# A change to a kernel

A Trainium2 kernel in raw Bass. Each change is traced through the code before it is run; then its result is given, and at the end why.

## The kernel

This version passes the check below. Parts that the changes do not touch are left out, as marked.

~~~python
import numpy as np
import math
import concourse.bass as bass
from concourse import mybir
from contextlib import ExitStack
F32, BF16, I32, U32 = mybir.dt.float32, mybir.dt.bfloat16, mybir.dt.int32, mybir.dt.uint32
F32R = mybir.dt.float32r
ALU, ACT, AX = mybir.AluOpType, mybir.ActivationFunctionType, mybir.AxisListType
P = 128
L, D, H, DH = 1024, 256, 16, 16
DC = D // P
G = 4
HALF = 512
KC = L // P
UPB = H // G
STEPS = (L // HALF) * KC
SPB = UPB * STEPS
LEAD = STEPS + 6
NPART, NTERM = 2, 3
Q_RUNS, K_RUNS = ((0, 0, 1), (1, 0, 2)), ((0, 0, 2), (2, 0, 1))
ROWS = NTERM * DH
# ... lines 22 to 24 left out
STACK_DMAS = 2 * (len(Q_RUNS) + len(K_RUNS))
FIRST_STACK_DMAS = 2 * NTERM * G
UNREAD = 19
NSTK = 3
NBR, NAR, NPR = 3, 2, 3
VW = DH + 1
PV_LAG = 2
TOP12 = -4096
EPS = 1e-5
NE, HID, NG, TOPK = 32, 128, 2, 2
# ... lines 35 to 42 left out
    at, out = 0, {}
# ... lines 44 to 55 left out
def schedule(nb):
    b_jobs, a_jobs = {}, {}
    put = lambda jobs, t, *job: jobs.setdefault(t, []).append(job)
    for b in range(nb):
# ... lines 60 to 87 stand in the diff
                  rank_sums=50, choices=52, table=53, E=55)
        rate = 2
# ... lines 90 to 99 stand in the diff
NSET = 7
SPILL = 3 * P
# ... lines 102 to 110 stand in the diff
NSP = 2 * NY
DEN_AT, NORM_AT, O_AT, SCALE_AT, T_AT, L_AT, TOP_AT, R_AT = 2, 10, 15, 26, 27, 31, 36, 44
OWNER_AT, LIST_AT, MARK_AT, STAGE_AT, W1_AT = (58, 94), (51, 80), 41, 33, 98
TABLE_STEPS, TABLE_RATE = 30, (6, 2)
FIRST_AT, LAST_AT, ADD_LAG = 9, 7, 4
AHEAD = 8
NGU, HT_LAG, DOWN_LAG = 3, 2, 3
# ... lines 118 to 126 left out
def program(nc, nb, dram, cols, width):
    b_jobs, a_jobs = schedule(nb)
# ... lines 129 to 139 left out
    b_no, a_no, nb_all, na_all = {}, {}, 0, 0
# ... lines 141 to 156 left out
    with ExitStack() as ctx:
        ps = lambda name, shape: ctx.enter_context(nc.psum_tensor(name, shape, F32))
        sem = lambda name: ctx.enter_context(nc.semaphore(name))
        class Region:
            def __init__(self, at, end):
                self.at, self.end = at, end
            def tensor(self, name, shape, dt=F32):
                t = nc.alloc_sbuf_tensor_at(name + "_sb", shape, dt, offset=self.at)
                self.at += -(-math.prod(shape[1:]) * (2 if dt == BF16 else 4) // 32) * 32
                assert self.at <= self.end, (name, self.at, self.end)
                return t
        kept = Region(SBUF_FROM, SBUF_TO)
        sb = kept.tensor
# ... lines 170 to 178 left out
        early_row = sb("early_row", [2, P], I32)
        WGU, WD, WE = NE * DC * 2 * HID, D, NE // WCHUNK
        w0_at = kept.at
        w1_at = w0_at + 4 * (WGU + (NE + WE) * WD) + 576
# ... lines 183 to 195 stand in the diff
        assert w0.at == w0_at + 4 * (WGU + WE * WD)
        q_stack[0], k_stack[0] = sb("q_stack0", [P, PAIRS_U, L]), sb("k_stack0", [P, PAIRS_U, L])
        o_feat, v_sb = [None] * 2, [None] * 2
        o_feat[0] = sb("o_feat0", [P, DC, L])
        v_sb[0] = sb("v_sb0", [P, KC * H * VW + DH])
        w1 = Region(w1_at, t_at)
        sb = w1.tensor
# ... lines 203 to 207 left out
        v_sb[1] = sb("v_sb1", [P, KC * H * VW + DH])
# ... lines 209 to 221 left out
        router = sb("router", [P, DC, NG * NE])
# ... lines 223 to 227 left out
        sb = attn.tensor
# ... lines 229 to 237 left out
        exps = shifted
# ... lines 239 to 245 stand in the diff
        ps_b = [ps(f"ps_b{i}", [P, HALF]) for i in range(NBR)]
        ps_o = ps("ps_o", [P, HALF])
# ... lines 248 to 257 left out
        def a_place(n):
            if n < a_lone:
# ... lines 260 to 265 stand in the diff
        s_set, s_ones = sem("constants_made"), sem("ones_made")
        s_bfill, s_bdrain = sem("b_filled"), sem("b_drained")
        s_afill, s_adrain = sem("a_filled"), sem("a_drained")
        s_pv, s_ocp = sem("pv_done"), sem("o_copied")
        s_den = sem("den_moved")
        s_oraw = sem("o_raw_out")
        s_swap, s_parts = sem("swapped_in"), sem("parts_out")
        s_pool, s_mask = sem("pool_step"), sem("upper_parts_made")
        s_stack = [sem(f"stack_in{i}") for i in range(NSTK)]
# ... lines 275 to 281 left out
        s_stage, s_marked = [sem(f"stage_in{i}") for i in range(2)], sem("stage_marked")
        s_list = [sem(f"rows_listed{i}") for i in range(2)]
        s_table, s_owner = sem("table_step"), sem("owners_made")
        consts = keep["consts"]
        last_use = lambda b: max(slot for slot, which, t in uses if which and t // KC == b)
        scale_at = lambda b: last_use(b) + ADD_LAG + 5
# ... lines 288 to 295 stand in the diff
            pool_order.append((SPB * b + (57 if b < nb - 1 else SPB), "bias_y", (b,)))
            if b < nb - 1:
                pool_order.append((SPB * (b + 1) + 11, "norm_o", (b,)))
                pool_order.append((chain_at(nb, b)["choose"], "choose", (b,)))
                pool_order.append((chain_at(nb, b)["rank_sums"], "rank_sums", (b,)))
                for t in range(KC):
                    pool_order.append((list_at(nb, b, t)[0], "list", (b, t)))
        pool_order.sort(key=lambda x: x[0])
# ... lines 304 to 310 stand in the diff
            if n == 0:
                eng.wait_ge(s_low, 2)
            else:
                eng.wait_ge(s_pool, split_done(n))
        listed_before = lambda b, t: 16 * (LISTS * (b * KC // 2 + (t // 2 if b < nb - 2 else 0)) + (TOPK * (t // 2) if b == nb - 2 else 0))
        stack_full = lambda u: 16 * (STACK_DMAS * (u // NSTK + 1) + (FIRST_STACK_DMAS - STACK_DMAS if u % NSTK == 0 else 0))
# ... lines 317 to 321 left out
                eng.wait_ge(s_swap, 16 * 2 * (2 * n + which - 1))
# ... lines 323 to 355 stand in the diff
                f, swapped, part = feat[which], swapped_of(0, 0, which), parts[which]
                for h in range(2):
                    half = slice(h * HALF, (h + 1) * HALF)
                    vec.wait_ge(s_bdrain, b_no["QK"[which], 0, 0, 2 * h + 1] + 1)
# ... lines 360 to 444 left out
        def attention_sync(sp):
            sp.dma_start(bias[:], dram["bias"][:]).then_inc(s_wq, 16)
            sp.dma_start(w_q[:], dram["w_q"][:]).then_inc(s_wq, 16)
            first_x(sp, 1)
            first_x(sp, 3)
            for dst, src in ((trig[:], "trig"), (consts[:], "consts"), (w_v[:], "w_v"), (w_o[:], "w_o"), (bo_row[:], "bo_row"),
# ... lines 451 to 457 stand in the diff
                    wait_split(sp, b * DC + c - 1)
                for lo, hi in ((0, P // 2), (P // 2, 0)):
                    sp.dma_start(swapped_of(b, c, which)[lo:lo + P // 2, :], feat[which][hi:hi + P // 2, :]).then_inc(s_swap, 16)
            def first_swap():
                for which in range(2):
                    for h in range(2):
                        half = slice(h * HALF, (h + 1) * HALF)
                        sp.wait_ge(s_bdrain, b_no["QK"[which], 0, 0, 2 * h + 1] + 1)
                        for lo, hi in ((0, P // 2), (P // 2, 0)):
                            sp.dma_start(swapped_of(0, 0, which)[lo:lo + P // 2, half],
                                         feat[which][hi:hi + P // 2, half]).then_inc(s_first_swap[which][h], 16)
# ... lines 469 to 478 stand in the diff
                first_part(sp, 0, 0, slice(6, 8))
# ... lines 480 to 517 left out
            def blank(i):
# ... lines 519 to 522 left out
                if at == 0:
                    spill = dram["rows"][g][NE * region(nb):, :].rearrange("(e r) w -> r e w", e=2)
# ... lines 525 to 533 stand in the diff
                    sp.wait_ge(s_bfill, b_no[("T", b - 1, KC // 2 - 1)] + 1)
# ... lines 535 to 541 left out
            def stage_in(b, t):
# ... lines 543 to 545 left out
                    sp.wait_ge(s_list[t % 2], listed_before(b, t))
# ... lines 547 to 553 stand in the diff
                    sp.wait_ge(s_bfill, b_no[("S", STEPS * (n_units - 2) - 1, heads_of(STEPS * (n_units - 2) - 1)[-1])] + 1)
                load_gate_up(sp, c)
            def first_down(c):
                if c < 4:
                    sp.wait_ge(s_bfill, b_no[("S", STEPS * (n_units - 1) - 1, heads_of(STEPS * (n_units - 1) - 1)[-1])] + 1)
# ... lines 559 to 569 left out
            for b in range(nb):
                for c in range(DC):
# ... lines 572 to 579 left out
                    for g in (2 * c, 2 * c + 1):
# ... lines 581 to 583 left out
                        else:
                            turns.append((t + 12, 0, first_stack, ()))
                turns.append((SPB * b + 54, 4, residual, (b,)))
                if b + 1 < nb:
# ... lines 588 to 594 stand in the diff
            for u in range(n_units):
                turns.append((STEPS * u - 3, 2, max_row, (u,)))
                if u + 1 < n_units:
                    turns.append((STEPS * (u + 1) + 2, 3, o_out, (sp, u)))
# ... lines 599 to 607 left out
        def attention_gpsimd(pool):
# ... lines 609 to 621 left out
            for _, name, args in pool_order:
                if name == "split" and args == (0, 0):
                    wait_split(pool, 0)
# ... lines 625 to 632 stand in the diff
                    pool.tensor_tensor(y[:, :, :], y[:, :, :], bo_row[:, :].unsqueeze(1).to_broadcast([P, KC, D]),
                                       ALU.add).then_inc(s_pool, 1)
                elif name == "norm_o":
                    norm_o(pool, *args)
# ... lines 637 to 654 left out
        def attention_scalar(act):
# ... lines 656 to 660 left out
            def arrived():
                filled[0] += 1
                act.wait_ge(s_bfill, filled[0])
# ... lines 664 to 686 stand in the diff
                if u:
                    act.wait_ge(s_mrow, 16 * 2 * NPART * u)
                act.activation(max_rows[:, :], src[0:G * KC * NPART, 0:P], ACT.Copy).then_inc(s_bdrain, 1)
            first_x(act, 0)
            first_x(act, 2)
            act.dma_start(w_k[:], dram["w_k"][:]).then_inc(s_wk, 16)
            for t in range(first, steps_end):
# ... lines 694 to 710 left out
                for name, *args in b_jobs.get(t, []):
                    if name in ("Q", "K"):
                        features("QK".index(name), *args)
                    elif name == "V":
                        values(*args)
                    elif name == "T":
                        columns(*args)
                    else:
                        maxima_rows(*args)
                for b in range(nb - 1):
                    at = chain_at(nb, b)
                    i, n = t - at["scale"], 1 if at["rate"] == 1 else 4
                    if 0 <= i < KC // n:
                        act.wait_ge(s_norm, NORM_STEPS * (b + 1))
                        for a in range(n * i, n * i + n):
                            act.activation(y[:, a, :], y[:, a, :], ACT.Identity, bias=shift[:, a:a + 1],
                                           scale=rstd[:, a:a + 1]).then_inc(s_scaled, 1)
                    if t == at["exp"]:
                        act.wait_ge(s_top, TOP_STEPS * (b + 1))
                        act.activation(exps[:, :], shifted[:, :], ACT.Exp).then_inc(s_eexp, 1)
        def attention_tensor(pe):
            b_next, a_next = [0], [0]
            def b_tile():
                n = b_next[0]
                b_next[0] += 1
                bank, b_last, a_last = b_place(n)
                if a_last is not None:
                    pe.wait_ge(s_adrain, a_last + 1)
                elif b_last >= 0:
                    pe.wait_ge(s_bdrain, b_last + 1)
                return bank
            def a_tile():
                n = a_next[0]
                a_next[0] += 1
                bank, last = a_place(n)
# ... lines 746 to 756 stand in the diff
                    pe.wait_ge(s_wk, 16)
                w = (w_q, w_k)[which]
                for dc in range(DC):
# ... lines 760 to 773 stand in the diff
                pe.wait_ge(s_scaled, KC * (b + 1))
                for a in range(2):
                    for dc in range(DC):
                        at = (a * DC + dc) * P
                        ins = pe.transpose(out[:, at:at + P], y[:, 2 * i + a, dc * P:(dc + 1) * P], con("ident"))
# ... lines 779 to 786 left out
            def project_out(b, i):
                out = a_tile()
                pe.wait_ge(s_pool, norm_o_done(b))
                for c in range(DC):
                    ins = pe.matmul(out[:, 0, 0:D], o_feat[b % 2][:, c, i * P:(i + 1) * P], w_o[:, c, :],
                                    start=c == 0, stop=c == DC - 1)
                ins.then_inc(s_afill, 1)
            def route(b, i):
                out = a_tile()
# ... lines 796 to 802 stand in the diff
                out = a_tile()
                pe.wait_ge(s_route, ROUTE_STEPS * (b + 1))
                for half, lhs in enumerate((ones_bf, tri_bf)):
                    for kk in range(TOPK):
                        ins = pe.matmul(out[:, half, :], lhs[:, :], hot[kk][:, :, :, :].rearrange("p g t e -> p (g t e)"),
# ... lines 808 to 825 left out
            def score(ta, side, kh, out):
# ... lines 827 to 831 left out
                ins = pe.matmul(out[:, kh, :], q_stack[u % NSTK][lo:lo + ROWS, jj, qt * P:(qt + 1) * P].bitcast(F32R),
                                k_stack[u % NSTK][lo:lo + ROWS, jj, kh * HALF:(kh + 1) * HALF].bitcast(F32R),
                                start=True, stop=True)
                if kh == 1:
                    ins.then_inc(s_afill, 1)
            def pv(t, lo, hi):
                u, s = divmod(t, STEPS)
                b, g = divmod(u, UPB)
                kc = s % KC
# ... lines 841 to 847 stand in the diff
                for j in range(G):
                    at = (kc * H + g * G + j) * VW
                    ins = pe.matmul(ps_o[32 * j:32 * j + 32, lo:hi], v[:, at:at + 32], probs[t % NPR][:, j, lo:hi],
# ... lines 851 to 853 left out
            for t in range(first, steps_end):
# ... lines 855 to 858 left out
                for k in range(2):
# ... lines 860 to 865 left out
                    if 0 <= t - PV_LAG < n_steps:
                        if in_a and 0 < (t - PV_LAG) % KC < KC - 1 and not b_jobs.get(t) and not a_jobs.get(t):
                            pv(t - PV_LAG, k * HALF // 2, (k + 1) * HALF // 2)
# ... lines 869 to 876 stand in the diff
                        columns(*args)
                    else:
                        maxima_rows(*args)
                if k_step(0, 0) <= t < k_step(0, 0) + UNREAD or (-LEAD <= t < 0 and t not in b_jobs):
# ... lines 881 to 890 left out
        def attention_vector(vec):
# ... lines 892 to 910 left out
            def take_early():
                src = arrived()
                vec.tensor_copy(early_row[:, :], src[0:2, 0, 0:P]).then_inc(s_adrain, 1)
            def split_max(u):
                vec.wait_ge(s_adrain, a_no[("A", STEPS * (u + 1) - 1)] + 2)
                if u:
                    vec.wait_ge(s_bfill, b_no[("M", u - 1)] + 1)
                vec.tensor_scalar(max_parts[:, :, 0, :].bitcast(I32), maxima[u % 2][:, :, :].bitcast(I32), TOP12, None,
                                  ALU.bitwise_and).then_inc(s_max, 1)
                vec.wait_ge(s_max, MAX_STEPS * u + 1)
# ... lines 921 to 929 stand in the diff
                yield 6
            def norm(b):
                at = NORM_STEPS * b
                for i in range(KC):
                    vec.wait_ge(s_adrain, a_no[("O", b, i)] + 1)
                    vec.bn_stats(stats[:, i, :], y[:, i, :]).then_inc(s_norm, 1)
                    yield 5
                vec.wait_ge(s_norm, at + KC)
                for i in range(KC):
                    vec.bn_aggr(mean_var[:, i, :], stats[:, i, :]).then_inc(s_norm, 1)
                    yield 1
                vec.wait_ge(s_norm, at + 2 * KC)
                yield from inverse_root(vec, s_norm, at + 2 * KC, mean_var[:, :, 1], rstd, half_var, newton)
                vec.wait_ge(s_norm, at + 2 * KC + 12)
                vec.scalar_tensor_tensor(shift[:, :], mean_var[:, :, 0], -1.0, rstd[:, :], ALU.mult, ALU.mult).then_inc(s_norm, 1)
                yield 1
            def top2(b):
                n = KC * NG
                at = TOP_STEPS * b
# ... lines 949 to 959 stand in the diff
                vec.tensor_tensor(shifted[:, n * NE:], top_val[:, :, 1], top_val[:, :, 0], ALU.subtract).then_inc(s_top, 1)
                yield 1
            def route(b):
                n = KC * NG
                at = ROUTE_STEPS * b
                vec.wait_ge(s_eexp, b + 1)
                vec.tensor_reduce(denom[:, :], exps[:, 0:n * NE].rearrange("p (a e) -> p a e", e=NE), AX.X, ALU.add).then_inc(s_route, 1)
                yield 6
                vec.wait_ge(s_route, at + 1)
                vec.reciprocal(denom[:, :], denom[:, :]).then_inc(s_route, 1)
                yield 1
            def marks(b):
                half = slice(b % 2 * KC, (b % 2 + 1) * KC)
                vec.wait_ge(s_route, ROUTE_STEPS * b + 6)
                for kk in range(TOPK):
                    vec.tensor_tensor(hot[kk][:, :, :, :],
                                      con("iota")[:, 0:NE].unsqueeze(1).unsqueeze(1).to_broadcast([P, NG, KC, NE]),
                                      keep["expert"][:, kk, :, half].unsqueeze(3).to_broadcast([P, NG, KC, NE]),
                                      ALU.is_equal).then_inc(s_route, 1)
                    yield 6
            def ranks(b):
                at = RANK_STEPS * b
                vec.wait_ge(s_rank, at + 1)
                vec.wait_ge(s_adrain, a_no[("R", b)] + 1)
                vec.tensor_tensor_scan(incl[:, :], scan_bf[:, :], totals[:, :], 0.0, ALU.mult, ALU.add).then_inc(s_rank, 1)
                yield 6
# ... lines 986 to 989 left out
            def ranks_of_choices(b):
                at = RANK_STEPS * b
                half = slice(b % 2 * KC, (b % 2 + 1) * KC)
                rr = rank_of[:, :].rearrange("p (g t e) -> p g t e", g=NG, t=KC)
                ii = incl[:, :].rearrange("p (g t e) -> p g t e", g=NG, t=KC)
                vec.wait_ge(s_rank, at + 8)
                vec.tensor_reduce(keep["rank"][:, 0, :, half], ii, AX.X, ALU.add).then_inc(s_rank, 1)
                yield 6
                vec.tensor_reduce(keep["rank"][:, 1, :, half], rr, AX.X, ALU.add).then_inc(s_rank, 1)
                yield 6
                vec.wait_ge(s_rank, at + 10)
                if b >= 2:
                    for i in range(2):
                        vec.wait_ge(s_list[i], 16 * LISTS * KC // 2 * (b - 1))
                vec.scalar_tensor_tensor(listed[:, :, :, half], keep["expert"][:, :, :, half], float(region(nb)),
                                         keep["rank"][:, :, :, half], ALU.mult, ALU.add).then_inc(s_rank, 1)
# ... lines 1006 to 1033 stand in the diff
                    cost = next(chore[2], None)
# ... lines 1035 to 1041 stand in the diff
            by_batch = [keep["tag"][:, kk, :, 0].rearrange("p (b t) -> p b t", t=KC) for kk in range(TOPK)]
            for kk in range(TOPK):
# ... lines 1044 to 1075 left out
        sb = tiles.tensor
# ... lines 1077 to 1206 left out
        ps_h, ps_y, ps_id = ps_b[0], [ps_b[1], ps_o], ps_o
# ... lines 1208 to 1453 left out
        def finish_scalar(act):
# ... lines 1455 to 1467 left out
            def rows_out(m):
# ... lines 1469 to 1473 left out
                act.activation(y_rows[m % NY][:, :], y_bank(m)[:, 0:D], ACT.Copy).then_inc(s_yr, 1)
            def drains():
# ... lines 1476 to 1482 stand in the diff
                    yield DEN_AT + 3 + i
                    spread_inverse(act, b, range(4 * i + 1, 4 * i + 4, 2))
                for i in range(2):
                    yield SCALE_AT + i
                    act.wait_ge(s_norm, NORM_STEPS * nb)
                    for a in range(4 * i, 4 * i + 4):
                        act.activation(y[:, a, :], y[:, a, :], ACT.Identity, bias=shift[:, a:a + 1],
                                       scale=rstd[:, a:a + 1]).then_inc(s_scaled, 1)
# ... lines 1491 to 1523 left out
        def finish_tensor(pe):
# ... lines 1525 to 1568 left out
            def project_out(i):
                pe.wait_ge(s_norm2, 2 * DC)
                for c in range(DC):
                    ins = pe.matmul(ps_id[:, 0:D], o_feat[b % 2][:, c, i * P:(i + 1) * P], w_o[:, c, :],
                                    start=c == 0, stop=c == DC - 1)
                ins.then_inc(s_cfill, 1)
            def transpose_x1(i):
                pe.wait_ge(s_scaled, KC * b + 2 * (i + 1))
                for a in range(2):
                    for dc in range(DC):
                        at = (a * DC + dc) * P
                        ins = pe.transpose(ps_id[:, at:at + P], y[:, 2 * i + a, dc * P:(dc + 1) * P], con("ident"))
                ins.then_inc(s_cfill, 1)
# ... lines 1582 to 1588 stand in the diff
                pe.wait_ge(s_route, ROUTE_STEPS * nb)
                for kk in range(TOPK):
                    ins = pe.matmul(ps_id[:, :], (ones_bf, tri_bf)[i][:, :], hot[kk][:, :, :, :].rearrange("p g t e -> p (g t e)"),
                                    start=kk == 0, stop=kk == TOPK - 1)
                ins.then_inc(s_cfill, 1)
# ... lines 1594 to 1596 left out
            def cuts(g):
                pe.wait_ge(s_cuts, 3 * g + 3)
                for h in range(2):
                    ins = pe.matmul(ps_id[:, h * P:(h + 1) * P], ones[:, :], cuts_in[h][:, :], start=True, stop=True)
# ... lines 1601 to 1929 left out
    put = lambda name, v: out.__setitem__((slice(None), slice(cols[name][0], cols[name][0] + cols[name][1])), v)
# ... lines 1931 to 1965 left out
def build(nc, nb, a):
    tokens = nb * L
    cols, width = const_layout(nb)
    dram = dict(a)
    dram["parts"] = nc.dram_tensor("parts_dram", [nb * DC, 2, NPART, P, L], F32, kind="Internal").ap()
    dram["den"] = nc.dram_tensor("den_dram", [nb, H, L], F32, kind="Internal").ap()
    dram["inv"] = nc.dram_tensor("inv_dram", [nb, H, L], F32, kind="Internal").ap()
    dram["x1"] = nc.dram_tensor("x1_dram", [tokens, D], F32, kind="Internal").ap()
    dram["rows"] = [nc.dram_tensor(f"rows_dram{g}", [list_rows(nb), ROW], F32, kind="Internal").ap() for g in range(NG)]
    dram["y"] = [nc.dram_tensor(f"y_dram{g}", [tokens * TOPK + n_tiles(tokens) * P, D], F32, kind="Internal").ap() for g in range(NG)]
# ... lines 1976 to 1980 left out
    nb = arrays["x"].shape[0]
    nc = bacc.Bacc("TRN2", target_bir_lowering=False, num_devices=1)
    args = {name: nc.dram_tensor(name, v.shape, mybir.dt.from_np(v.dtype), kind="ExternalInput").ap()
            for name, v in arrays.items()}
# ... lines 1985 to 1987 left out
~~~

## The check

Each version is built for the chip and then run in the instruction-level simulator with its race detector on. The run must end, and the outputs must be finite and agree with the reference within bounds. A version can fail by a data race, a semaphore race, a deadlock, NaN or inf, wrong values, a read of memory that it has not written, or a refusal by the build. The simulator fills memory that was never written with NaN and refuses most reads of bytes that still belong to an earlier tile.

## Change 1, to the kernel above

~~~diff
--- before.py
+++ after.py
@@ -60,28 +60,38 @@
         start, end = SPB * b, SPB * (b + 1)
         for u in range(UPB):
             put(b_jobs, start + STEPS * u - 4, "M", UPB * b + u)
-        for c, at in enumerate((start - 56, start - 33 if b else start - 21)):
-            for q in range(QUARTERS):
-                put(b_jobs, at + q, "Q", b, c, q)
-                put(b_jobs, at + QUARTERS + q, "K", b, c, q)
-        for i in range(KC):
-            put(b_jobs, start - 7 + i, "V", b, i)
+        if b == 0:
+            for c, at in enumerate((start - 56, start - 21)):
+                for q in range(QUARTERS):
+                    put(b_jobs, at + q, "Q", b, c, q)
+                    put(b_jobs, at + QUARTERS + q, "K", b, c, q)
+            for i in range(KC):
+                put(b_jobs, start - 7 + i, "V", b, i)
+        else:
+            for c in range(DC):
+                for h in range(2):
+                    at = start + PHASE_AT[2 * c + h]
+                    put(b_jobs, at, "Q", b, c, h)
+                    put(b_jobs, at + 2, "K", b, c, h)
+                    if c == 1:
+                        put(b_jobs, at + 4, "V", b, 2 * h)
+                        put(b_jobs, at + 6, "V", b, 2 * h + 1)
         if b == nb - 1:
             continue
         at = chain_at(nb, b)
         for i in range(KC):
             put(a_jobs, at["O"] + i, "O", b, i)
         for i in range(KC // 2):
-            put(b_jobs, at["T"] + i // at["rate"], "T", b, i)
-            put(a_jobs, at["L"] + i // at["rate"], "L", b, i)
+            put(b_jobs, at["T"] + (2 * i if at["rate"] == 1 else i // 2), "T", b, i)
+            put(a_jobs, at["L"] + (2 * i if at["rate"] == 1 else i // 2), "L", b, i)
         put(a_jobs, at["R"], "R", b)
     put(a_jobs, chain_at(nb, nb - 2)["E"], "E")
     return b_jobs, a_jobs
 def chain_at(nb, b):
     end = SPB * (b + 1)
     if b < nb - 2:
-        at = dict(O=22, norm=23, scale=39, T=48, L=50, x1=48, top2=57, exp=67, route=73, choose=74, marks=75, R=78, ranks=79,
-                  rank_sums=80, choices=86)
+        at = dict(O=22, norm=23, scale=43, T=52, L=54, x1=52, top2=61, exp=71, route=75, choose=76, marks=77, R=81, ranks=82,
+                  rank_sums=83, choices=88)
         rate = 1
     else:
         at = dict(O=22, norm=23, scale=38, T=40, L=41, x1=40, top2=43, exp=45, route=46, choose=46, marks=47, R=48, ranks=49,
@@ -90,10 +100,11 @@
     return dict({name: end + t for name, t in at.items()}, rate=rate)
 def list_at(nb, b, t):
     if b < nb - 3:
-        return SPB * (b + 2) + (27 if t < KC - 2 else 38) + LISTS * t, 1
+        return SPB * (b + 2) + (28 if t < KC - 2 else 38) + LISTS * t, 1
     if b == nb - 3:
-        return SPB * (b + 2) + 26 + LISTS * t // 2, 2
+        return SPB * (b + 2) + 28 + LISTS * t // 2, 2
     return SPB * (b + 1) + 54 + t, 2
+PRODUCTS = ((0, 0), (0, 1), (1, 0))
 BLANK = 4
 TAG = 1 + 2
 ROW = D + TAG
@@ -102,9 +113,14 @@
 LISTS = NG * TOPK
 QUARTERS = 4
 QUARTER = L // QUARTERS
+pieces = lambda b: 2 if b else QUARTERS
+v_jobs = lambda b: KC // 2 if b else KC
 HEADS, LONE_HEADS = (0, 2, 1, 3), (0, 1, 2, 3)
 MAX_STEPS, NORM_STEPS, TOP_STEPS, ROUTE_STEPS, RANK_STEPS = 2, 2 * KC + 13, 2 * KC * NG + 2, 8, 11
-SPLIT_STEPS = 8
+SPLIT_STEPS = 10
+PHASES = 4
+PHASE_AT = (-57, -48, -28, -15)
+X_AT, X_SPLIT_AT = (-74, -54, -45, -21), (-61, -51, -37, -18)
 SPILL_STEPS = 5
 LAST_RANK_STEPS = 13
 NXG, NXT, NY, NBK = 10, 3, 6, 4
@@ -183,13 +199,18 @@
         t_at = w1_at + 4 * WGU
         w0 = Region(w0_at, w1_at)
         sb = w0.tensor
+        rounded = Region(w0.at, w0.at + 4 * (2 * DC * HALF + 3 * DC * D))
         x_t = sb("x_t", [P, DC, L])
-        w_q, w_k, w_v = (sb(n, [P, DC, D]) for n in ("w_q", "w_k", "w_v"))
+        x_in = x_t[:, :, :].rearrange("p c l -> p (c l)")[:, DC * HALF:].rearrange("p (c l) -> p c l", c=DC)
+        w_qkv = sb("w_qkv", [P, 3, DC, D])
+        w_q, w_k, w_v = (w_qkv[:, i] for i in range(3))
+        x_parts, w_lower = rounded.tensor("x_parts", [P, 2, DC, HALF], F32R), rounded.tensor("w_lower", [P, 3, DC, D], F32R)
         trig = sb("trig", [P, 2, L])
-        feat_qk = sb("feat_qk", [P, 2, L])
-        feat = [feat_qk[:, i, :] for i in range(2)]
         swapped_tile = sb("swapped", [P, L])
         parts = [sb(f"parts_{n}", [P, NPART, L]) for n in "qk"]
+        feat = [parts[i][:, 1, :] for i in range(2)]
+        w_upper = sb("w_upper", [P, 3, DC, D], F32R)
+        w0.at += 4 * DC * D
         q_stack, k_stack = [None] * NSTK, [None] * NSTK
         q_stack[2], k_stack[2] = sb("q_stack2", [P, PAIRS_U, L]), sb("k_stack2", [P, PAIRS_U, L])
         w_o = sb("w_o", [P, DC, D])
@@ -239,7 +260,15 @@
         rank_of = logits[:, :, :].rearrange("p a e -> p (a e)")
         tri = o_den[:, 0, 0:P]
         x1_cols = lambda x: x.rearrange("p (t c q) -> p t c q", c=DC, q=P)
-        x1_of = lambda b: x1_cols(parts[0][:, :, :].rearrange("p n l -> p (n l)") if b < nb - 2 else v_sb[b % 2][:, 0:KC * D])
+        def x1_of(b, t):
+            if b < nb - 2:
+                return x1_cols(parts[t // (KC // 2)][:, 0, :])[:, t % (KC // 2)]
+            return x1_cols(v_sb[b % 2][:, 0:KC * D])[:, t]
+        def x1_pair(b, i):
+            if b < nb - 2:
+                at = 2 * i % (KC // 2)
+                return x1_cols(parts[2 * i // (KC // 2)][:, 0, :])[:, at:at + 2]
+            return x1_cols(v_sb[b % 2][:, 0:KC * D])[:, 2 * i:2 * i + 2]
         first_k_swapped = y[:, 0:L // D, :].rearrange("p t d -> p (t d)")
         swapped_of = lambda b, c, which: first_k_swapped if (b, c, which) == (0, 0, 1) else swapped_tile[:, :]
         ps_a = [ps(f"ps_a{i}", [P, 2, HALF]) for i in range(NAR)]
@@ -260,6 +289,7 @@
                 return ps_a[n % NAR], n - NAR
             return ps_a[1], n - 1 if n > a_lone else max(a for a in range(a_lone) if a % NAR == 1)
         s_par, s_xt, s_y = sem("parameters_in"), sem("x_t_in"), sem("y_in")
+        s_xupper, s_xlower, s_wparts = sem("x_upper_made"), sem("x_lower_made"), sem("w_parts_made")
         s_wq, s_wk, s_quarter = sem("w_q_and_bias_in"), sem("w_k_in"), [sem(f"first_x_t_in{q}") for q in range(QUARTERS)]
         s_turn, s_low = sem("first_rotation_step"), sem("first_lower_made")
         s_first_swap = [[sem(f"first_swapped_in_{n}{h}") for h in range(2)] for n in "qk"]
@@ -288,8 +318,13 @@
         out_at = lambda b: scale_at(b) + KC // 2 + 1
         con = lambda name: consts[:, cols[name][0]:cols[name][0] + cols[name][1]]
         pool_no = {}
-        k_step = lambda b, c: SPB * b + (-48, -16)[c]
-        pool_order = []
+        k_step = lambda b, c: SPB * b + ((-45, -12) if b else (-48, -16))[c]
+        x_no = lambda b, phase: PHASES * (b - 1) + phase
+        x_used = lambda b, phase: (b_no[("K", b, 0, phase)] if phase < 2 else b_no[("V", b, 2 * phase - 3)]) + 1
+        pool_order = [(1, "w_parts", ())]
+        for b in range(1, nb):
+            for phase in range(PHASES):
+                pool_order.append((max(SPB * b + X_SPLIT_AT[phase], 3), "x_parts", (b, phase)))
         for b in range(nb):
             for c in range(DC):
                 pool_order.append((k_step(b, c), "split", (b, c)))
@@ -304,7 +339,8 @@
         count = 0
         for _, name, args in pool_order:
             pool_no[(name, args)] = count
-            count += {"split": SPLIT_STEPS if args != (0, 0) else 0, "bias_y": 1, "norm_o": 2 * DC, "choose": 0, "rank_sums": 0, "list": 0}[name]
+            count += {"split": SPLIT_STEPS if args != (0, 0) else 0, "bias_y": 1, "norm_o": 2 * DC, "choose": 0, "rank_sums": 0, "list": 0,
+                      "x_parts": 0, "w_parts": 0}[name]
         norm_o_done = lambda b: pool_no[("norm_o", (b,))] + 2 * DC
         split_done = lambda n: pool_no[("split", divmod(n, DC))] + SPLIT_STEPS
         def wait_split(eng, n):
@@ -323,33 +359,36 @@
         def rotate(eng, b, c, which):
             at = pool_no[("split", (b, c))] + 3 * which
             f = feat[which]
-            eng.wait_ge(s_bdrain, b_no[("QK"[which], b, c, QUARTERS - 1)] + 1)
+            eng.wait_ge(s_bdrain, b_no[("QK"[which], b, c, pieces(b) - 1)] + 1)
             wait_swapped(eng, b, c, which)
             swapped = swapped_of(b, c, which)
             eng.tensor_tensor(f[:, :], f[:, :], trig[:, 0, :], ALU.mult).then_inc(s_pool, 1)
             eng.tensor_tensor(swapped, swapped, trig[:, 1, :], ALU.mult).then_inc(s_pool, 1)
             eng.wait_ge(s_pool, at + 2)
             eng.tensor_tensor(f[:, :], f[:, :], swapped, ALU.add).then_inc(s_pool, 1)
-        def lower(eng, b, c, which):
+        def part(eng, b, c, which):
             n = b * DC + c
-            eng.wait_ge(s_mask, 2 * n + which + 1)
-            if n:
-                eng.wait_ge(s_parts, 16 * 2 * n)
+            at = pool_no[("split", (b, c))] + 6 + 2 * which
+            if which == 0 and c == 1 and b >= 2:
+                eng.wait_ge(s_afill, a_no[("L", b - 2, KC // 2 - 1)] + 1)
+            eng.wait_ge(s_parts, 16 * 2 * n)
             if n == 1:
                 eng.wait_ge(s_stack[0], stack_full(0))
-            eng.tensor_tensor(parts[which][:, 1, :], feat[which][:, :], parts[which][:, 0, :],
-                              ALU.subtract).then_inc(s_pool, 1)
-        def upper(vec, b, c, which):
-            n = b * DC + c
-            vec.wait_ge(s_pool, pool_no[("split", (b, c))] + 3 * (which + 1))
-            if which == 0 and c == 1 and b >= 2:
-                vec.wait_ge(s_afill, a_no[("L", b - 2, KC // 2 - 1)] + 1)
-            if n:
-                vec.wait_ge(s_parts, 16 * 2 * n)
-            if n == 1:
-                vec.wait_ge(s_stack[0], stack_full(0))
-            vec.tensor_scalar(parts[which][:, 0, :].bitcast(I32), feat[which][:, :].bitcast(I32), TOP12, None,
-                              ALU.bitwise_and).then_inc(s_mask, 1)
+            eng.wait_ge(s_pool, at)
+            eng.tensor_copy(parts[which][:, 0, :].bitcast(F32R), feat[which]).then_inc(s_pool, 1)
+            eng.wait_ge(s_pool, at + 1)
+            eng.tensor_tensor(feat[which], feat[which], parts[which][:, 0, :], ALU.subtract).then_inc(s_pool, 1)
+        def x_split(eng, b, phase):
+            n = x_no(b, phase)
+            eng.wait_ge(s_xt, 16 * (n + 1))
+            eng.tensor_copy(x_parts[:, 0], x_in).then_inc(s_xupper, 1)
+            eng.wait_ge(s_xupper, n + 1)
+            eng.tensor_tensor(x_parts[:, 1], x_in, x_parts[:, 0].bitcast(F32), ALU.subtract).then_inc(s_xlower, 1)
+        def w_split(eng):
+            eng.wait_ge(s_bfill, max(b_no[("K", 0, 1, QUARTERS - 1)], b_no[("V", 0, KC - 1)]) + 1)
+            eng.tensor_copy(w_upper[:, :, :, :], w_qkv[:, :, :, :]).then_inc(s_wparts, 1)
+            eng.wait_ge(s_wparts, 1)
+            eng.tensor_tensor(w_lower[:, :, :, :], w_qkv[:, :, :, :], w_upper[:, :, :, :].bitcast(F32), ALU.subtract).then_inc(s_wparts, 1)
         def first_split(vec):
             steps = 0
             for which in range(2):
@@ -451,7 +490,7 @@
                              (router[:], "router"), (tri, "tri")):
                 sp.dma_start(dst, dram[src][:]).then_inc(s_par, 16)
             def swap(b, c, which):
-                sp.wait_ge(s_bdrain, b_no[("QK"[which], b, c, QUARTERS - 1)] + 1)
+                sp.wait_ge(s_bdrain, b_no[("QK"[which], b, c, pieces(b) - 1)] + 1)
                 if which == 1:
                     sp.wait_ge(s_pool, pool_no[("split", (b, c))] + 3)
                 else:
@@ -469,10 +508,10 @@
             def parts_out(b, c, which):
                 if (b, c) == (0, 0):
                     wait_split(sp, 0)
+                    sp.wait_ge(s_mask, 2)
                     sp.wait_ge(s_stack[0], stack_full(0))
                 else:
-                    sp.wait_ge(s_pool, pool_no[("split", (b, c))] + 7 + which)
-                sp.wait_ge(s_mask, 2 * (b * DC + c) + which + 1)
+                    sp.wait_ge(s_pool, pool_no[("split", (b, c))] + 6 + 2 * (which + 1))
                 sp.dma_start(dram["parts"][b * DC + c, which].rearrange("t p l -> p t l"),
                              parts[which][:, :, :]).then_inc(s_parts, 16)
             def first_stack():
@@ -525,9 +564,15 @@
                     sp.dma_start(spill[0:P], blank_row[:, :].unsqueeze(1).to_broadcast([P, 2, ROW])).then_inc(s_blank, 16)
                 sp.dma_start(rows[0:P, at:at + BLANK, :], blank_row[:, :].unsqueeze(1).to_broadcast([P, BLANK, ROW])
                              ).then_inc(s_blank, 16)
-            def next_x(b):
-                sp.wait_ge(s_bfill, max(b_no[("K", b - 1, 1, QUARTERS - 1)], b_no[("V", b - 1, KC - 1)]) + 1)
-                sp.dma_start(x_t[:, :, :], dram["x_t"][b]).then_inc(s_xt, 16)
+            def next_x(b, phase):
+                h = phase % 2
+                if (b, phase) == (1, 0):
+                    sp.wait_ge(s_bfill, max(b_no[("K", 0, 1, QUARTERS - 1)], b_no[("V", 0, KC - 1)]) + 1)
+                elif phase == 0:
+                    sp.wait_ge(s_bfill, x_used(b - 1, PHASES - 1))
+                else:
+                    sp.wait_ge(s_bfill, x_used(b, phase - 1))
+                sp.dma_start(x_in, dram["x_t"][b, :, :, h * HALF:(h + 1) * HALF]).then_inc(s_xt, 16)
             def residual(b):
                 if b:
                     sp.wait_ge(s_x1, 16 * b)
@@ -547,7 +592,7 @@
                 sp.dma_start(stage[t % 2][:, :, 0:D], dram["x1"][m * P:(m + 1) * P, :].unsqueeze(1).to_broadcast([P, TOPK, D])
                              ).then_inc(s_stage[t % 2], 16)
             def first_gate_up(c):
-                sp.wait_ge(s_bfill, b_no[("V", nb - 1, KC - 1)] + 1)
+                sp.wait_ge(s_bfill, b_no[("V", nb - 1, KC // 2 - 1)] + 1)
                 sp.wait_ge(s_pool, split_done(nb * DC - 1))
                 sp.wait_ge(s_parts, 16 * 2 * nb * DC)
                 if c >= 6:
@@ -588,7 +633,8 @@
                     turns.append((SPB * (b + 1) + 3, 4, den_in, (b,)))
                     turns.append((SPB * (b + 1) + 9, 4, den_out, (b,)))
                     turns.append((chain_at(nb, b)["x1"], 5, x1_out, (b,)))
-                    turns.append((SPB * b + 3, 6, next_x, (b + 1,)))
+                    for phase in range(PHASES):
+                        turns.append((max(SPB * (b + 1) + X_AT[phase], 0.5), 6, next_x, (b + 1, phase)))
                     for t in range(KC):
                         at, rate = list_at(nb, b, t)
                         turns.append((at - 1.5 * LISTS / rate, 7, stage_in, (b, t)))
@@ -625,8 +671,12 @@
                 elif name == "split":
                     rotate(pool, *args, 0)
                     rotate(pool, *args, 1)
-                    lower(pool, *args, 0)
-                    lower(pool, *args, 1)
+                    part(pool, *args, 0)
+                    part(pool, *args, 1)
+                elif name == "x_parts":
+                    x_split(pool, *args)
+                elif name == "w_parts":
+                    w_split(pool)
                 elif name == "bias_y":
                     b, = args
                     pool.wait_ge(s_y, 16 * (b + 1))
@@ -664,23 +714,27 @@
                 return b_place(filled[0] - 1)[0]
             def features(which, b, c, q):
                 src = arrived()
+                n = L // pieces(b)
                 if q == 0 and (b, c) != (0, 0):
-                    wait_split(act, b * DC + c - 1)
-                act.activation(feat[which][:, q * QUARTER:(q + 1) * QUARTER], src[:, 0:QUARTER], ACT.Identity,
+                    act.wait_ge(s_parts, 16 * 2 * (b * DC + c))
+                    if (b, c) == (0, 1):
+                        act.wait_ge(s_stack[0], stack_full(0))
+                act.activation(feat[which][:, q * n:(q + 1) * n], src[:, 0:n], ACT.Identity,
                                bias=bias[:, which, c:c + 1]).then_inc(s_bdrain, 1)
             def values(b, i):
                 src = arrived()
                 if b >= 2:
                     act.wait_ge(s_pv, SPB * (b - 1))
-                act.activation(v_sb[b % 2][:, i * H * VW:(i + 1) * H * VW].rearrange("p (h d) -> p h d", d=VW)[:, :, 0:DH],
-                               src[:, 0:D].rearrange("p (h d) -> p h d", d=DH), ACT.Copy).then_inc(s_bdrain, 1)
+                n = KC // v_jobs(b)
+                act.activation(v_sb[b % 2][:, n * i * H * VW:n * (i + 1) * H * VW].rearrange("p (h d) -> p h d", d=VW)[:, :, 0:DH],
+                               src[:, 0:n * D].rearrange("p (h d) -> p h d", d=DH), ACT.Copy).then_inc(s_bdrain, 1)
             def columns(b, i):
                 src = arrived()
                 if b < nb - 2:
                     act.wait_ge(s_parts, 16 * 2 * ((b + 2) * DC + 1))
                 else:
                     act.wait_ge(s_pv, SPB * (b + 1))
-                act.activation(x1_of(b)[:, 2 * i:2 * i + 2, :, :], src[:, :].rearrange("p (a b c) -> p a b c", a=2, b=DC),
+                act.activation(x1_pair(b, i), src[:, :].rearrange("p (a b c) -> p a b c", a=2, b=DC),
                                ACT.Copy).then_inc(s_bdrain, 1)
             def maxima_rows(u):
                 src = arrived()
@@ -746,11 +800,9 @@
                 if last >= 0:
                     pe.wait_ge(s_adrain, last + 1)
                 return bank
-            def features(which, b, c, q):
+            def first_features(which, c, q):
                 out = b_tile()
-                if b:
-                    pe.wait_ge(s_xt, 16 * b)
-                elif c == 0 and which == 0:
+                if c == 0 and which == 0:
                     pe.wait_ge(s_wq, 16 * 2)
                     pe.wait_ge(s_quarter[q], 16)
                 elif c == 0 and q == 0:
@@ -760,14 +812,31 @@
                     ins = pe.matmul(out[:, 0:QUARTER], w[:, dc, c * P:(c + 1) * P], x_t[:, dc, q * QUARTER:(q + 1) * QUARTER],
                                     start=dc == 0, stop=dc == DC - 1)
                 ins.then_inc(s_bfill, 1)
-            def values(b, i):
+            def first_values(i):
                 out = b_tile()
-                if (b, i) == (0, 0):
+                if i == 0:
                     pe.wait_ge(s_ones, 2 * NSTK + 3)
                     pe.wait_ge(s_par, 16 * 7)
                 for dc in range(DC):
                     ins = pe.matmul(out[:, 0:D], x_t[:, dc, i * P:(i + 1) * P], w_v[:, dc, :],
                                     start=dc == 0, stop=dc == DC - 1)
+                ins.then_inc(s_bfill, 1)
+            def features(which, b, c, h):
+                out = b_tile()
+                pe.wait_ge(s_wparts, 2)
+                pe.wait_ge(s_xlower, x_no(b, 2 * c + h) + 1)
+                for n, (dc, w, x) in enumerate((dc, w, x) for dc in range(DC) for w, x in PRODUCTS):
+                    ins = pe.matmul(out[:, :], (w_upper, w_lower)[w][:, which, dc, c * P:(c + 1) * P],
+                                    x_parts[:, x, dc, :], start=n == 0, stop=n == DC * len(PRODUCTS) - 1)
+                ins.then_inc(s_bfill, 1)
+            def values(b, i):
+                out = b_tile()
+                pe.wait_ge(s_xlower, x_no(b, 2 + i // 2) + 1)
+                for a in range(2):
+                    at = (2 * i + a) % (KC // 2) * P
+                    for n, (dc, w, x) in enumerate((dc, w, x) for dc in range(DC) for w, x in PRODUCTS):
+                        ins = pe.matmul(out[:, a * D:(a + 1) * D], x_parts[:, x, dc, at:at + P],
+                                        (w_upper, w_lower)[w][:, 2, dc, :], start=n == 0, stop=n == DC * len(PRODUCTS) - 1)
                 ins.then_inc(s_bfill, 1)
             def columns(b, i):
                 out = b_tile()
@@ -796,7 +865,7 @@
                 pe.wait_ge(s_bdrain, b_no[("T", b, i)] + 1)
                 for a in range(2):
                     for dc in range(DC):
-                        ins = pe.matmul(out[:, 0, a * NG * NE:(a + 1) * NG * NE], x1_of(b)[:, 2 * i + a, dc, :], router[:, dc, :],
+                        ins = pe.matmul(out[:, 0, a * NG * NE:(a + 1) * NG * NE], x1_of(b, 2 * i + a)[:, dc, :], router[:, dc, :],
                                         start=dc == 0, stop=dc == DC - 1)
                 ins.then_inc(s_afill, 1)
             def count(b):
@@ -841,7 +910,7 @@
                 if lo == 0:
                     pe.wait_ge(s_bdrain, b_no[("S", t, heads_of(t)[-1])] + 1)
                     if t % SPB == 0:
-                        pe.wait_ge(s_bdrain, b_no[("V", b, KC - 1)] + 1)
+                        pe.wait_ge(s_bdrain, b_no[("V", b, v_jobs(b) - 1)] + 1)
                     if kc == 0 and t:
                         pe.wait_ge(s_ocp, t // KC)
                 v = v_sb[b % 2]
@@ -869,8 +938,12 @@
                         elif k == 0:
                             pv(t - PV_LAG, 0, HALF)
                 for name, *args in b_jobs.get(t, []):
-                    if name in ("Q", "K"):
+                    if name in ("Q", "K") and args[0] == 0:
+                        first_features("QK".index(name), *args[1:])
+                    elif name in ("Q", "K"):
                         features("QK".index(name), *args)
+                    elif name == "V" and args[0] == 0:
+                        first_values(args[1])
                     elif name == "V":
                         values(*args)
                     elif name == "T":
@@ -921,9 +994,6 @@
                 vec.tensor_tensor(max_parts[:, :, 1, :], maxima[u % 2][:, :, :], max_parts[:, :, 0, :],
                                   ALU.subtract).then_inc(s_max, 1)
                 yield 2
-            def split_upper(b, c, which):
-                upper(vec, b, c, which)
-                yield 4
             def recip(b):
                 vec.wait_ge(s_den, 16 * ((2 + H) * b + 1))
                 vec.reciprocal(den[:, :], den[:, :]).then_inc(s_recip, 1)
@@ -949,11 +1019,11 @@
                 vec.wait_ge(s_adrain, a_no[("L", b, KC // 2 - 1)] + 1)
                 for i in range(n):
                     vec.max(top_val[:, i, :], logits[:, i, :]).then_inc(s_top, 1)
-                    yield 1
+                    yield 2
                 vec.wait_ge(s_top, at + n)
                 for i in range(n):
                     vec.max_index(top_idx[:, i, :], top_val[:, i, :], logits[:, i, :]).then_inc(s_top, 1)
-                    yield 1
+                    yield 3
                 vec.tensor_tensor(shifted[:, 0:n * NE].rearrange("p (a e) -> p a e", e=NE), logits[:, :, :],
                                   top_val[:, :, 0:1].to_broadcast([P, n, NE]), ALU.subtract).then_inc(s_top, 1)
                 yield 6
@@ -1006,28 +1076,27 @@
                 yield 1
             chores = [(STEPS * u - 6, 0, split_max(u)) for u in range(n_units)]
             for b in range(nb):
-                for c in range(DC):
-                    if b or c:
-                        at = k_step(b, c) + (8 + c if b else 10)
-                        chores += [(at, 0, split_upper(b, c, 0)), (at + 3, 0, split_upper(b, c, 1))]
                 end = SPB * (b + 1)
                 if b < nb - 1:
                     at = chain_at(nb, b)
                     chores += [(end + 8, 1, recip(b)), (at["norm"], 2, norm(b)), (at["top2"], 3, top2(b)), (at["route"], 4, route(b)),
                                (at["marks"], 4, marks(b)), (at["ranks"], 5, ranks(b)), (at["choices"], 6, ranks_of_choices(b))]
             chores.append((chain_at(nb, nb - 2)["table"], 7, early_table()))
+            room = [0]
             def between(t):
                 held = [name for name, *_ in b_jobs.get(t, []) + a_jobs.get(t, [])]
                 if t + LEAD >= n_steps:
-                    room = 1 << 30
+                    room[0] = 1 << 30
                 elif t >= SPB * (nb - 1):
-                    room = 4
+                    room[0] = min(room[0], 0) + 6
                 elif "O" in held:
-                    room = 5
+                    room[0] = min(room[0], 0) + 6
+                elif any(name in held for name in "QKV"):
+                    room[0] = min(room[0], 0) + 14
                 else:
-                    room = 7 if any(name in held for name in "QKV") else 0
+                    room[0] = min(room[0], 0) + (5 if "T" in held else 1)
                 while True:
-                    ready = [x for x in chores if x[0] <= t and (room > 0 or x[1] == 0)]
+                    ready = [x for x in chores if x[0] <= t and (room[0] > 0 or x[1] == 0)]
                     if not ready:
                         break
                     chore = min(ready, key=lambda x: (x[1] != 0, x[0]))
@@ -1035,7 +1104,7 @@
                     if cost is None:
                         chores.remove(chore)
                     else:
-                        room -= cost
+                        room[0] -= cost
             vec.wait_ge(s_par, 16 * 7)
             first_split(vec)
             vec.memset(keep["counts"][:, 0, :, :], float(P)).then_inc(s_set, 1)
@@ -1476,7 +1545,7 @@
                 for i in range(KC // 2):
                     yield T_AT + i + 1
                     act.wait_ge(s_cfill, c_no[("T", i)] + 1)
-                    act.activation(x1_of(b)[:, 2 * i:2 * i + 2, :, :], ps_id[:, :].rearrange("p (a b c) -> p a b c", a=2, b=DC),
+                    act.activation(x1_pair(b, i), ps_id[:, :].rearrange("p (a b c) -> p a b c", a=2, b=DC),
                                    ACT.Copy).then_inc(s_cdrain, 1)
             def chain():
                 for i in range(4):
@@ -1582,7 +1651,7 @@
             def route(i):
                 for a in range(2):
                     for dc in range(DC):
-                        ins = pe.matmul(ps_id[:, a * NG * NE:(a + 1) * NG * NE], x1_of(b)[:, 2 * i + a, dc, :], router[:, dc, :],
+                        ins = pe.matmul(ps_id[:, a * NG * NE:(a + 1) * NG * NE], x1_of(b, 2 * i + a)[:, dc, :], router[:, dc, :],
                                         start=dc == 0, stop=dc == DC - 1)
                 ins.then_inc(s_cfill, 1)
             def count(i):
~~~

### Trace

1. Hunks in order.
 - `schedule`: for b≥1, Q/K become half-row jobs at `PHASE_AT` and V becomes four double jobs. T and L are spaced by two steps.
 - `chain_at`, `list_at`: new step numbers, top2=61 and exp=71 for b<nb-2.
 - Constants: `SPLIT_STEPS` 10, phases, `PRODUCTS`.
 - Memory: `x_in`, `x_parts`, `w_lower` alias `x_t`/`w_qkv`; `feat` becomes `parts[:,1]`; `w_upper` is new.
 - `x1_of`/`x1_pair` use `parts[:,0]`. New semaphores `s_xupper`, `s_xlower`, `s_wparts`.
 - Pool: `part`, `x_split`, `w_split` replace `lower`/`upper`.
 - SP: `next_x` by phase, `parts_out`, `first_gate_up`.
 - ACT: `features`, `values`, `columns`. PE: three-product `features`/`values`.
 - Vector: `split_upper` removed, costs of `top2` raised, `room` carried between steps.

2. Space. `x_t` takes 8192 bytes and `w_qkv` 6144, and `rounded` is 4*(2048+1536)=14336, exactly both. `x_parts` is 8192, so `x_parts[:,1]` lies on `x_in` (the last 4096 bytes of `x_t`), and `w_lower` lies on `w_qkv`. `feat_qk` (8192) leaves; `w_upper` (6144) plus `w0.at += 4 * DC * D` (2048) enters. The total is unchanged, so the `w0.at` assert holds.

3. Can a phase overwrite x that PE still reads? For (1,0), the DMA waits for K(0,1,3) and V(0,7). Phase 1 waits K(1,0,0), phase 2 K(1,0,1), phase 3 V(1,1), and the next batch V(b-1,3). `x_split` then waits `16 * (n + 1)` on `s_xt`, so the write of `x_parts[:,0]` follows the same reads. The subtraction waits `s_xupper` and is elementwise in place. PE waits `s_xlower`. For b=1 the DMA turns 0.5, 10, 19, 43, splits 3, 13, 27, 46 and jobs 7, 16, 36, 49 are in a workable order.

4. Weights. `w_split` waits for the last K and V of batch 0, and each `features` waits `s_wparts` 2 before reading either half. `values` follows `features` on the same queue. Every F32R operand here is written through an F32R view by Pool in SBUF. Closed.

5. Does `feat` in `parts[:,1]` lose data? ACT waits `s_parts` 32*(2b+c) before the first piece of Q and of K, so the earlier `parts_out` has read both halves. For (0,1) it also waits `stack_full(0)`. `part` counts pool_no+6, 7 for Q and +8, 9 for K, ten increments with rotate's six; `parts_out` waits +8 and +10. The body of `first_split` is left out.

6. x1. `columns(b)` waits parts_out of (b+2,0); `part` of (b+2,1) waits for the last L(b) before it writes `parts[:,0]`. Tiles 0..3 lie in parts[0] and 4..7 in parts[1] in both helpers. Q(b+2,1) meanwhile writes only `parts[:,1]`. This closes with `wait_ge(s_afill, a_no[("L", b - 2, KC // 2 - 1)] + 1)`.

7. V tiles. A double job writes two 256-column groups of one bank in turn; the second start clears only bits, and the first group is already complete, so its data stays. ACT copies 32 heads at 2i*H*VW. `pv` waits V(b,3). Sound.

8. Does the Vector queue emit `top2` early enough? Take steps relative to `end` = SPB*(b+1), SPB=64, b<nb-2. `top2` becomes ready at 61. Its cost is 16*2 + 16*3 + 6 + 1 = 87. ACT runs `if t == at["exp"]: act.wait_ge(s_top, TOP_STEPS * (b + 1))` at step 71, with TOP_STEPS=34, so all 34 operations are required.

9. The budget by hand. `room[0] = min(room[0], 0) + ...`, so surplus is dropped and debt is kept. Jobs of batch b+2 (start at 64) fall at 7, 9, 16, 18, 36..42, 49..55, the last V at 55. T falls at 52..58, O at 22..29. Batch b+3 begins with Q at 71 and K at 73. Hence steps 61 to 70 give 1 each, step 71 gives 14, step 72 gives 1, step 73 gives 14: 40 by step 73, plus at most one overshoot. The first max at 61 leaves room -1, step 62 raises it to 0, step 63 allows the next: one max per two steps. At 70 about five are out; by 73 the maxima are barely done and almost every `max_index` is unissued. Even through 82 the sum is about 75, below 87.

10. Is there a milder case? For b=nb-3, steps from 64 lie in `t >= SPB * (nb - 1)` and give 6 each. Then 61..63 give 3 and 64..71 give 48, 51 in all; 87 comes near step 77. For b=nb-2, top2 is at 43, where `t + LEAD >= n_steps` holds (LEAD=22), so the room is unlimited. The fault therefore needs nb≥3. The value of nb is not printed; the separate branch `b < nb - 3` in `list_at` suggests at least four.

11. Can Vector reach the later steps while ACT stands at 71? ACT drains the S tiles, and PE's `b_tile` waits `s_bdrain` for one of NBR=3 banks before filling it. With ACT stopped, PE stops within about a step of 72. Vector's per-step tiles come from PE, so Vector halts near there too, with the rest of `top2` behind those waits in its queue. In the passing version V jobs at 57..64 gave 7 each (56 against a cost of 39), so exp at 67 was met. The call site of `between` is left out; even two calls a step would give about 50 by step 72.

12. A second place with the same shape: R at 81 on PE waits `s_route`, which needs `marks` after `route` after exp, again beyond the budget. By contrast `norm`, at 23, gets eight steps of 6 and the 14s from 36, and meets scale at 43.

13. Weighing. Memory, aliasing and counts close. The carried `room` starves `top2` between 61 and 71, ACT waits on `s_top`, PE on ACT, Vector on PE: a cycle on every schedule if nb≥3. The forecast is a deadlock; the doubt lies in the unseen nb and call site.

Verdict before the run: it deadlocks (chance of passing: 33 in 100).

### Result

The version deadlocked.

~~~text
DeadlockException: Deadlock detected!
simulate(): machine quiescent with 63 timeline(s) still parked — deadlock:
  core 0 I-11854: parked on SemWait { wait: SyncWait { sync_type: semaphore, id: 140, ant_name: Some("top2_step"), wait_mode: sem_ge_imm, wait_value: Some(34), wait_reg: None }, receive_overhead_ns: 8 }
  core 0 I-23851: parked on SemWait { wait: SyncWait { sync_type: semaphore, id: 121, ant_name: Some("b_drained"), wait_mode: sem_ge_imm, wait_value: Some(607), wait_reg: None }, receive_overhead_ns: 29 }
[cut]
~~~

## Trying a fix

Steps 8 to 11 found this: ACT is parked on `top2_step` at 34, batch 0's `TOP_STEPS`, and the wait on `b_drained` at 607 is likely PE behind it. The message is cut. Step 12's route and marks share the starvation; extra room while these chores are ready leaves their prices and `norm` pacing alone.

~~~diff
--- before.py
+++ after.py
@@ -1088,4 +1088,6 @@
                 if t + LEAD >= n_steps:
                     room[0] = 1 << 30
+                elif any(x[0] <= t and x[1] in (3, 4, 5) for x in chores):
+                    room[0] = min(room[0], 0) + 14
                 elif t >= SPB * (nb - 1):
                     room[0] = min(room[0], 0) + 6
~~~

From step 61 each step brings 14, so the cost of 87 is spent in seven steps, by 67, before exp at 71. Route and marks then meet R at 81. These chores finish before the O steps at 22 to 29, so `norm` keeps its pace there. For these chores the ready steps still guard every producer. The risk is a second hidden fault, such as late `ranks_of_choices` behind `norm`, or a race in the aliased x and parts tiles. Chance of passing: 66 in 100.

The patched version deadlocked.

~~~text
DeadlockException: Deadlock detected!
simulate(): machine quiescent with 55 timeline(s) still parked — deadlock:
  core 0 I-12228: parked on SemWait { wait: SyncWait { sync_type: semaphore, id: 129, ant_name: Some("parts_out"), wait_mode: sem_ge_imm, wait_value: Some(224), wait_reg: None }, receive_overhead_ns: 8 }
  core 0 I-12230: parked on DeviceAcquire { device: Engine { engine: Activation, component: WAIT_STAGE }, role: OTHER, parts: DeviceParts { mask: 65535, mode: 0 } }
  core 0 I-24535: parked on DeviceAcquire { device: Engine { engine: PE, component: WAIT_STAGE }, role: OTHER, parts: DeviceParts { mask: 65535, mode: 0 } }
  core 0 I-24535: parked on SemWait { wait: SyncWait { sync_type: semaphore, id: 121, ant_name: Some("b_drained"), wait_mode: sem_ge_imm, wait_value: Some(728), wait_reg: None }, receive_overhead_ns: 29 }
[cut]
~~~

### A second try, on top of the first

The run shows the first fault gone and one it hid. `parts_out` at 224 is 16*2*7, the wait before Q of (3,1) at step 192-28=164; PE's wait on `b_drained` at 728 likely trails it. The message is cut. Batch 0's `ranks_of_choices` is ready at 64+88=152, but norm(1) is ready at 128+23=151 and sorts first. Its cost, over 40, outlasts the 6s of 151 to 157 and the 1s up to 163. Pool's list(0,0) at 156 needs those ranks, likely by a left-out wait. SP's `stage_in` of t=2, turn 158, waits for that list, likely ahead of `parts_out` of (3,0). ACT thus waits on work that Vector holds for a later step. The change moved choices from 86 to 88, past norm. The chore must finish before 87: ready at 85, after rank_sums at 83, with the raised room.

~~~diff
--- before.py
+++ after.py
@@ -92,5 +92,5 @@
     if b < nb - 2:
         at = dict(O=22, norm=23, scale=43, T=52, L=54, x1=52, top2=61, exp=71, route=75, choose=76, marks=77, R=81, ranks=82,
-                  rank_sums=83, choices=88)
+                  rank_sums=83, choices=85)
         rate = 1
     else:
@@ -1088,5 +1088,5 @@
                 if t + LEAD >= n_steps:
                     room[0] = 1 << 30
-                elif any(x[0] <= t and x[1] in (3, 4, 5) for x in chores):
+                elif any(x[0] <= t and x[1] in (3, 4, 5, 6) for x in chores):
                     room[0] = min(room[0], 0) + 14
                 elif t >= SPB * (nb - 1):
~~~

Choices cost about 13 and get 14 at step 85 and again at 86 if ranks left a debt, so they are out before norm at 87 and the lists at 92. Pool runs rank_sums before the split of (3,0), so the earlier wait closes no cycle. Norm keeps its pace. The doubt lies in the left-out turn steps of SP and in races that the two deadlocks may have hidden. Chance of passing: 66 in 100.

The patched version passed the check.

The pass confirms that both deadlocks are cured; no chip ran the patched version. The extra room gives up part of the budget's restraint on Vector, in several batches. Neither hunk of the last try was tested alone. The printed yields of `norm` sum to 49, before `inverse_root`, against the 42 + 6 = 48 of steps 151 to 163. "The chore must finish before 87" is too strict: to run ahead of norm it need only be ready no later than norm, and in the passing version it was ready at 86, where the budget of 5 could not cover its cost of 13. Pool's wait and SP's turn order were guessed from left-out lines.

## Why change 1 failed

The rule comes from the code: an in-order queue has to emit every increment that another engine waits for before its own progress depends on work that this engine does behind that wait. Before the change `top2` cost 39, and the V jobs at 57 to 64 gave 7 each, 56 before `exp=67`.

The second fault, likely, falls under the same rule with one more choice in it: among chores of nonzero priority number the queue takes the one that became ready first, so two steps' difference decides whether a short chore runs before or after a long one. Before the change `choices=86` came ahead of the next batch's norm at 87.

A chip would hang too: the Trainium skill's TensorE page gives Vector and Scalar strict FIFO queues.

The trace in hindsight. The forecast was right. Steps 8, 9 and 11 decided it.

Step 9 is false in "40 by step 73": 10 + 14 + 1 + 14 is 39. Step 12 is false in "it gets eight steps of 6": from 23 to 29 there are seven. Step 1 is too wide in "T and L are spaced by two steps": that holds only where `at["rate"] == 1`; for b=nb-2 they keep `i // 2`.

The first result shows that batch 0 is stuck in a branch that needs nb of at least 3. The second run's wait belongs to batch 3, so nb is at least 4. The call site of `between`, which step 11 left open, is still not printed; the deadlock shows only that it did not save the version. Step 11's "within about a step" rests on partly left-out lines.

Step 12's second place, R at 81, was given room in the first try and was not run in isolation. The trace did not follow `ranks_of_choices` against the next batch's norm, where the second deadlock likely lay. The patched version runs with the chore ready at 85.

To carry over. When a change moves jobs or edits costs in a kernel whose queue emits chores by a per-step budget, sum the budget from the chore's start to the step where another engine waits for its last increment, and compare it with the chore's full cost. Count the chores that sort ahead of it too, and do this for every later chore of the chain.
